# A change to a kernel

A Trainium2 kernel in raw Bass. Each change is traced through the code before it is run; then its result is given, and at the end why.

## The inputs

From the reference program:

~~~python
kernel_name = 'mk_decoder_postln_d2_seqx_r8_e9dd71'
~~~

The reference program's inputs, by name, type and shape:

~~~text
x: float32 [4, 256, 256]
ctx_1024: float32 [4, 256, 128]
fside_BxSx2_0: float32 [4, 256, 2]
L0_attn_Wq: float32 [256, 1024]
L0_attn_Wk: float32 [256, 1024]
L0_attn_Wv: float32 [256, 2048]
L0_attn_Wg: float32 [256, 2048]
L0_attn_Ws: float32 [256, 1024]
L0_attn_Wo: float32 [2048, 256]
L0_attn_g_norm_weight: float32 [128]
L0_xattn_in_proj_w: float32 [256, 128]
L0_xattn_conv_w: float32 [256, 4]
L0_xattn_conv_b: float32 [256]
L0_xattn_x_proj_w: float32 [40, 256]
L0_xattn_dt_proj_w: float32 [256, 8]
L0_xattn_dt_proj_b: float32 [256]
L0_xattn_A_log: float32 [256, 16]
L0_xattn_D: float32 [256]
L0_ffn_w_router: float32 [64, 256]
L0_ffn_wg: float32 [64, 256, 176]
L0_ffn_wv: float32 [64, 256, 176]
L0_ffn_wo: float32 [64, 176, 256]
L0_ffn_swg: float32 [256, 176]
L0_ffn_swv: float32 [256, 176]
L0_ffn_swo: float32 [176, 256]
L1_attn_wq: float32 [256, 256]
L1_attn_bq: float32 [256]
L1_attn_wk: float32 [256, 256]
L1_attn_bk: float32 [256]
L1_attn_wv: float32 [256, 256]
L1_attn_bv: float32 [256]
L1_attn_wo: float32 [256, 256]
L1_attn_bo: float32 [256]
L1_xattn_Wq: float32 [256, 256]
L1_xattn_Wkv: float32 [128, 512]
L1_xattn_Wout: float32 [256, 256]
L1_xattn_bout: float32 [256]
L1_ffn_c_fc: float32 [256, 1024]
L1_ffn_c_proj: float32 [256, 1024]
~~~

## The kernel

This version passes the check below. Parts that the changes do not touch are left out, as marked.

~~~python
import itertools
from contextlib import ExitStack
import numpy as np
import concourse.bass as bass
from concourse import mybir
F32 = mybir.dt.float32
BF16 = mybir.dt.bfloat16
ALU = mybir.AluOpType
ACT = mybir.ActivationFunctionType
AX = mybir.AxisListType
P = 128
B, T, D = 4, 256, 256
TOK = B * T
TILES = TOK // P
# ... lines 15 to 21 left out
ET = DI // P
XD = DR + 2 * DS
E, TOPK, F = 64, 6, 176
# ... lines 25 to 27 left out
NJ = 4
OVER = TOK * TOPK // P
NBLK = E + OVER
COLS = NBLK + NJ
FIXED = E // NJ
RING = 2
RANKS = 8
CHUNK = TOPK // 2
# ... lines 36 to 40 left out
XH, XD_H = 32, 8
XPAIRS = XH // 2
SLOT = 64
Q_PARTS, K_PARTS = (0, 0, 1, 0, 1, 2), (0, 1, 0, 2, 1, 0)
SHIFT = 6 * XD_H
GH = P // (2 * XD_H)
# ... lines 47 to 50 left out
STEPS = ITEMS // 2
# ... lines 52 to 104 left out
ACT_STATS = (0, 1)
# ... lines 106 to 113 left out
def at(i, per, c):
    return i * per + c
def build(nc, a, out):
    with ExitStack() as ctx:
        mem = [ctx]
        def sb(name, shape, dt=F32):
            return mem[-1].enter_context(nc.sbuf_tensor(name, shape, dt))
        def sem(name):
            return ctx.enter_context(nc.semaphore(name))
        ps = ctx.enter_context(nc.psum_tensor("ps", [P, 8, 512], F32))
        PJ, AB, X, Y = 0, 2, 4, 6
# ... lines 125 to 132 left out
        row_sum = sb("row_sum", [P, len(ACT_STATS)])
        row_off = sb("row_off", [P, len(ACT_STATS)])
# ... lines 135 to 159 left out
        on = sb("on", [P, TILES * 2, DV])
# ... lines 161 to 220 left out
        iota = sb("iota", [P, P])
# ... lines 222 to 237 left out
        slot_blk = sb("slot_blk", [P, TILES, TOPK])
        slot_row = sb("slot_row", [P, TILES, TOPK])
# ... lines 240 to 244 left out
        tok_of = sb("tok_of", [P, COLS], U32)
        tok_cur = sb("tok_cur", [P, NJ], U32)
        tok_code = sb("tok_code", [P, TILES, TOPK])
        spare = sb("spare", [P, COLS])
        row_of = sb("row_of", [P, COLS], U32)
        row_cur = sb("row_cur", [P, NJ], U32)
        row_last = sb("row_last", [P, NJ], U32)
        pick = sb("pick", [P, TOPK, E])
        pick_w = sb("pick_w", [P, TILES, TOPK])
# ... lines 254 to 258 left out
        row_hot = sb("row_hot", [P, 2, TOPK, P])
        blk_hot = sb("blk_hot", [P, 2, TOPK, COLS])
        code_f, tok_f = blk_hot[:, 0, 0], blk_hot[:, 0, 1]
# ... lines 262 to 272 left out
        l_bo = sb("l_bo", [P, D])
        head_mask = sb("head_mask", [P, KVW])
        loop_mem = ExitStack()
# ... lines 276 to 282 stand in the diff
        xg = sb("xg", [P, NJ, D])
        xgT = sb("xgT", [P, NJ, KD * P])
        sh_gv = sb("sh_gv", [P, KD, 2 * F])
# ... lines 286 to 289 left out
        lqT = sb("lqT", [P, KD, TOK])
# ... lines 291 to 326 left out
        f_rmax = sb("f_rmax", [P, 4])
        f_back = sb("f_back", [P, 4])
        ksT = sb("ksT", [P, XPAIRS, TOK], BF16)
        mem.pop()
        last_mem.close()
        x_dram = nc.dram_tensor("x_dram", (TOK, D), F32).ap()
        y_dram = nc.dram_tensor("y_dram", (RANKS * TOK + NJ * P, D), F32).ap()
        shift_dram = nc.dram_tensor("shift_dram", (HALVES, 3, 32 * P), BF16).ap()
        x_dbl_dram = nc.dram_tensor("x_dbl_dram", (XD, TOK), F32).ap()
        x_loaded = sem("x_loaded")
        const_loaded = sem("const_loaded")
        const_set = sem("const_set")
        qks_loaded = sem("qks_loaded")
# ... lines 340 to 399 left out
        act_stats = sem("act_stats")
        moe_consts = sem("moe_consts")
        route_mm = sem("route_mm")
# ... lines 403 to 408 stand in the diff
        gather_due = sem("gather_due")
        x_stored = sem("x_stored")
        gathered = [sem(f"gathered{j}") for j in range(NJ)]
        w_loaded = [sem(f"w_loaded{j}") for j in range(NJ)]
        y_stored = [sem(f"y_stored{j}") for j in range(NJ)]
# ... lines 414 to 423 left out
        down_copied = sem("down_copied")
# ... lines 425 to 476 left out
        def bank(n, a=0, b=512):
            return ps[:, n, a:b]
# ... lines 479 to 484 left out
        def _(sp):
# ... lines 486 to 543 left out
            sp.dma_start(x_bo[:], a["x_bo"].to_broadcast([P, D])).then_inc(layer_loaded, 16)
            def load_block(e, j, gv, dn):
                sp.dma_start(gv, a["w_gv"][bass.ds(e, 1)].rearrange("a p k n -> (a p) k n")).then_inc(w_loaded[j], 16)
                sp.dma_start(dn, a["w_dn"][bass.ds(e, 1)].rearrange("a p k n -> (a p) k n")).then_inc(w_loaded[j], 16)
# ... lines 548 to 558 left out
            sp.dma_start(l_bkv[:], a["l_bkv"].to_broadcast([P, 2 * D])).then_inc(layer_loaded, 16)
            sp.dma_start(l_bo[:], a["l_bo"].to_broadcast([P, D])).then_inc(layer_loaded, 16)
            with sp.Fori(0, FIXED // RING - 1) as d:
                for r in range(RING):
                    for j in range(NJ):
                        sp.wait_ge(down_copied, at(d * RING + r, NJ, j + 1) + TILES)
# ... lines 565 to 570 left out
            with sp.Fori(FIXED, used) as i:
                for j in range(NJ):
                    e = sp.value_load(expert_row[0:1, bass.ds(i * NJ + (j - E), 1)], min_val=0, max_val=E - 1)
                    buf = bass.ds((i & 1) * NJ + j, 1)
                    sp.wait_ge(down_copied, at(i - RING, NJ, j + 1) + TILES)
# ... lines 576 to 583 left out
            for j in range(NJ):
                sp.wait_ge(y_stored[j], at(used, 16, 0))
                sp.sem_inc(load_due, 1)
            by_token = y_dram[0:RANKS * TOK, :].rearrange("(q e) d -> q (e d)", e=RANKS)
            for c in range(2 * TILES):
                if c >= 4:
                    sp.wait_ge(combined, B + CHUNK * (c - 3))
                first = (1 + CHUNK * (c % 2)) * D
# ... lines 592 to 612 left out
        def _(pe):
# ... lines 614 to 836 left out
            def shared_up(tiles):
                for t in tiles:
                    if t >= NJ:
                        pe.wait_ge(down_copied, t - NJ + 1)
# ... lines 841 to 850 left out
            for t in range(TILES):
                for q in range(t + 1):
                    last = mm(ps[:, X + 1, t * E:(t + 1) * E], ones_bf[:] if q < t else tri_bf[:], chosen_bf[:, q, :],
                              start=(q == 0), stop=(q == t))
            for t in range(TILES):
                last = mm(ps[:, Y, 0:E], ones_bf[:], chosen_bf[:, t, :], start=(t == 0), stop=(t == TILES - 1))
            last.then_inc(route_mm, 1)
            shared_down(range(NJ))
# ... lines 859 to 866 stand in the diff
                    last.then_inc(hot_used, 1)
            pe.wait_ge(route_vec, 4)
            nc.tensor.transpose(ps[0:1, Y, 0:P], blk_expert[:], ident[:]).then_inc(route_mm, 1)
# ... lines 870 to 875 left out
            def group(i, gv, dn):
                def up_g(j):
                    pe.wait_ge(xgT_copied, at(i, NJ, j + 1))
                    pe.wait_ge(w_loaded[j], at(i, 32, 32))
                    pe.wait_ge(down_copied, at(i, NJ, j + 1) + TILES - NJ)
                    gate_up(2 * j + 1, lambda k: xgT[:, j, k * P:(k + 1) * P], lambda k: gv(j, k))
                def turn_up(j):
                    turn_hid(i * NJ + (j + TILES), j, 2 * j + 1)
                for j in range(NJ):
                    up_g(j)
                    if j >= 2:
                        turn_up(j - 2)
                for j in range(NJ):
                    down(i * NJ + (j + TILES), j, 2 * j + 1, lambda f: dn(j, f))
                    turn_g(i + 1, j)
                    if j + 2 < NJ:
                        turn_up(j + 2)
            pe.wait_ge(down_copied, TILES)
# ... lines 894 to 896 left out
            with pe.Fori(0, FIXED // RING) as d:
                for r in range(RING):
                    group(d * RING + r, lambda j, k: w_gv[:, r * NJ + j, k, :], lambda j, f: w_dn[0:FH, r * NJ + j, f, :])
            used = used_groups(pe)
            with pe.Fori(FIXED, used) as i:
                group(i, lambda j, k: w_gv[:, bass.ds((i & 1) * NJ + j, 1), k, :].rearrange("p a n -> p (a n)"),
                      lambda j, f: w_dn[0:FH, bass.ds((i & 1) * NJ + j, 1), f, :].rearrange("p a n -> p (a n)"))
            def copy_x_wait(n):
                pe.wait_ge(xT_copied, 4 * TURN[f"x{n}"] + 4)
            pe.wait_ge(down_copied, at(used, NJ, 0) + TILES)
# ... lines 907 to 1072 left out
            def rows(r):
# ... lines 1074 to 1076 left out
                first = unit_banks("rows", r)
# ... lines 1078 to 1084 left out
            def turn_shift(u):
                pe.wait_ge(shift_split, 5 * (u + 1))
                first = unit_banks("shift", u)
# ... lines 1088 to 1115 left out
            def sort_heads(n, part_of):
                if part_of == 0:
                    pe.wait_ge(raw_copied, 2 * n + 2)
                first = unit_banks("divide", n)
# ... lines 1120 to 1223 left out
        def _(pool):
            nc.gpsimd.memset(x_pad[:, :, :, 0:DC - 1], 0.0).then_inc(pool_set, 1)
            G = nc.gpsimd
            pool.wait_ge(scan_consts, 48)
            for e in range(ET):
                pool.wait_ge(u_ready, e + 1)
                G.tensor_scalar(y[:, e], u[:, e], s_cols[:, e, DC + 2:DC + 3], None, ALU.mult).then_inc(pool_set, 1)
            pool.wait_ge(pool_set, 3)
            def drive_of(m):
# ... lines 1233 to 1236 left out
                G.tensor_tensor(drive_buf(m), du[:, e], b_row[:, n % 2], ALU.mult).then_inc(drive_ready, 1)
            def read_of(m, last_scan):
# ... lines 1239 to 1241 left out
                G.tensor_tensor(state_of(m), state_of(m), c_row[:, n % 2], ALU.mult).then_inc(read_out, 1)
# ... lines 1243 to 1245 left out
                G.tensor_tensor(y[:, e], y[:, e], state_of(m), ALU.add).then_inc(y_added, 1)
# ... lines 1247 to 1252 left out
            for e in range(ET):
                pool.wait_ge(softplus_step, 4 + 2 * e)
                G.tensor_tensor(du[:, e], delta[:, e], u[:, e], ALU.mult).then_inc(pool_set, 1)
# ... lines 1256 to 1264 left out
            G.memset(ones_bf[:], 1.0).then_inc(pool_set, 1)
            G.memset(k_st[:, :, :, SHIFT:SHIFT + 3], 1.0).then_inc(pool_set, 1)
            G.memset(k_st[:, :, :, SHIFT + 3:SLOT], 0.0).then_inc(pool_set, 1)
            pool.wait_ge(layer_loaded, 128)
            pi = float(np.pi)
            for half, freq in enumerate((1.0, 0.01)):
                for n in range(2):
                    out = ang[:, :, n, half::2]
                    G.tensor_scalar(out, pos[:], freq, (0.5 * pi, 0.0)[n], ALU.mult, ALU.add).then_inc(angle, 1)
            pool.wait_ge(angle, 4)
            G.tensor_scalar(turns[:], ang[:], 0.5 / pi, ROUND, ALU.mult, ALU.add).then_inc(angle, 1)
            pool.wait_ge(angle, 5)
            G.tensor_scalar(turns[:], turns[:], -ROUND, -2.0 * pi, ALU.add, ALU.mult).then_inc(angle, 1)
            pool.wait_ge(angle, 6)
            G.tensor_tensor(ang[:], ang[:], turns[:], ALU.add).then_inc(angle, 1)
            pool.wait_ge(angle, 7)
            in_pi = 3.1415925
            G.tensor_scalar(ang[:], ang[:], in_pi, -in_pi, ALU.min, ALU.max).then_inc(angle, 1)
            pool.wait_ge(route_vec, 5)
            pool.wait_ge(x_stored, 16)
# ... lines 1285 to 1292 stand in the diff
            for i in range(FIXED):
                for j in range(NJ):
                    pool.wait_ge(xg_turned, NJ * i + j + 1)
                    gather(j, tok_of[:, NJ * (i + 1) + j:NJ * (i + 1) + j + 1])
                    if i == 1 and j == 0:
# ... lines 1298 to 1304 stand in the diff
                    pool.wait_ge(gathered[j], at(i, 16, 16))
                    pool.sem_inc(gather_due, 1)
                    pool.wait_ge(y_stored[j], at(i, 16, -16))
                    pool.sem_inc(gather_due, 1)
                G.tensor_copy(tok_cur[:], tok_of[:, bass.ds(i * NJ + NJ, NJ)]).then_inc(tok_picked, 1)
                pool.wait_ge(tok_picked, at(i, 1, 1 - FIXED))
                pool.sem_inc(gather_due, 1)
                G.tensor_copy(row_cur[:], row_of[:, bass.ds(i * NJ - NJ, NJ)]).then_inc(row_picked, 1)
                pool.wait_ge(row_picked, at(i, 1, 1 - FIXED))
                for j in range(NJ):
                    pool.sem_inc(gather_due, 1)
                    pool.wait_ge(xg_turned, at(i, NJ, j + 1))
                    pool.sem_inc(gather_due, 1)
# ... lines 1318 to 1330 stand in the diff
                    G.tensor_tensor(r, r, bias[:].unsqueeze(1).to_broadcast([P, 2, D]), ALU.add).then_inc(bias_added, 1)
            pool.wait_ge(x_turned, 4 * TURN["x2"] + 4)
            pool.wait_ge(elu_done, 8)
            add_bias(l_bo)
            G.memset(q_st[:, 0:6, :, SHIFT:SLOT], 0.0).then_inc(pool_set, 1)
            pool.wait_ge(bias_added, B)
            pool.wait_ge(attended, TILES)
            G.memset(v_cols[:], 0.0).then_inc(pool_set, 1)
            G.memset(q_st[:, 6:8, :, SHIFT:SLOT], 0.0).then_inc(pool_set, 1)
            pool.wait_ge(pool_set, 11)
            for s in range(2):
                den = QUAD // 2 + XD_H * s
                G.memset(v_cols[:, s, :, :, den:den + XD_H], 1.0).then_inc(pool_set, 1)
# ... lines 1344 to 1348 left out
            def place_v(s):
                b, half, first = s % STEPS // 2, s % 2, s // STEPS * (GH * XD_H) + 4 * XD_H * (s % 2)
                pool.wait_ge(pv_ready, s + 1)
                G.tensor_copy(v_cols[:, half, :, :, XD_H * half:XD_H * (half + 1)],
                              x_v[:, 2 * b:2 * b + 2, first:first + 4 * XD_H].rearrange("p t (h d) -> p t h d", h=4)
                              ).then_inc(v_placed, 1)
            def split_shift(u):
# ... lines 1356 to 1359 left out
                G.tensor_scalar(parts[:, 0], row_max[:, c], -1.0, None, ALU.mult).then_inc(shift_split, 1)
                pool.wait_ge(shift_split, n + 1)
                G.tensor_tensor(row_max[:, c], row_max[:, c], parts[:, 0], ALU.add).then_inc(shift_split, 1)
                pool.wait_ge(shift_split, n + 2)
                G.tensor_scalar(parts[:, 1], row_max[:, c], -1.0, None, ALU.mult).then_inc(shift_split, 1)
                pool.wait_ge(shift_split, n + 3)
                G.tensor_tensor(row_max[:, c], row_max[:, c], parts[:, 1], ALU.add).then_inc(shift_split, 1)
                pool.wait_ge(shift_split, n + 4)
                G.tensor_scalar(parts[:, 2], row_max[:, c], -1.0, None, ALU.mult).then_inc(shift_split, 1)
# ... lines 1369 to 1390 left out
        def _(act):
            def f(out, in_, func, **kw):
                return nc.scalar.activation(out, in_, func, **kw)
            def copy_qk(i, pieces):
                for n in pieces:
                    act.wait_ge(proj_ready, at(i, 14, n + 1))
                    dst = (qT, kT)[n // 2]
                    f(dst[:, (n % 2) * 512:(n % 2) * 512 + 512], bank(PJ + n % 2), ACT.Copy).then_inc(qk_copied, 1)
# ... lines 1399 to 1402 left out
            def log_sums(i):
# ... lines 1404 to 1406 left out
                f(zT[:], zT[:], ACT.Exp, scale=-1.0).then_inc(zi_ready, 1)
            def rms(i):
# ... lines 1409 to 1411 left out
                f(rstd[:], log_ms[:], ACT.Exp, scale=-0.5).then_inc(rstd_ready, 1)
            def decay_at(i, slot):
# ... lines 1414 to 1421 left out
                f(decay[:, e].rearrange("p (b t) -> p b t", b=B)[:, :, 1:T],
                  delta[:, e].rearrange("p (b t) -> p b t", b=B)[:, :, 1:T], ACT.Exp,
                  scale=a_neg[:, e, n:n + 1]).then_inc(decay_ready, 1)
            def copy_inner_rows():
                for half in range(2):
                    act.wait_ge(scan_mm, 4 + half + 1)
                    f(x_dbl[:, half * 512:(half + 1) * 512], ps[0:XD, AB + half, :], ACT.Copy).then_inc(x_dbl_copied, 1)
            def softplus_parts(e):
                for half in range(2):
                    c = slice(half * 512, (half + 1) * 512)
                    act.wait_ge(scan_mm, 6 + 2 * e + half + 1)
                    f(delta[:, e, c], bank(AB + half), ACT.Relu, bias=s_cols[:, e, DC + 1:DC + 2]).then_inc(scan_act, 1)
                    f(conv[:, e, c], bank(AB + half), ACT.Abs, bias=s_cols[:, e, DC + 1:DC + 2]).then_inc(scan_act, 1)
            def step(i, last_pair):
                for n in range(2):
                    act.wait_ge(e_turned, at(i, 2, n + 1))
                    f(e_tok[:, 4 * n:4 * n + 4, :].rearrange("p a b -> p (a b)"), bank(X + n),
                      ACT.Copy).then_inc(e_copied, 1)
                def values_and_gate(t):
                    act.wait_ge(proj_ready, at(i, 14, 7 + t))
                    f(v[:, t, :], bank(PJ + t % 2, 0, 256), ACT.Copy)
                    f(th[:, t, :], bank(PJ + t % 2, 256, 512), ACT.Tanh, scale=0.5).then_inc(tanh_ready, 1)
# ... lines 1444 to 1456 left out
                f(slot_exp[:], okn[:], ACT.Exp, scale=DK ** -0.5).then_inc(slots_exp, 1)
# ... lines 1458 to 1466 left out
                if i == 0:
                    act.wait_ge(scan_act, 12)
                    f(conv, conv, ACT.Exp, scale=-1.0).then_inc(scan_act, 1)
                for b in range(B):
                    act.wait_ge(o_ready, at(i, 4, b + 1))
                    f(sq_of(b).rearrange("p a b -> p (a b)"), bank(X + b), ACT.Square).then_inc(squares_ready, 1)
# ... lines 1473 to 1482 left out
                for b in range(B):
# ... lines 1484 to 1488 left out
                    f(oT[:, :, 2 * b * P:(2 * b + 2) * P], bank(AB + b % 2).rearrange("p (h t) -> p h t", h=2), ACT.Copy,
                      scale=gn_half[:]).then_inc(oT_copied, 1)
# ... lines 1491 to 1493 left out
            for e in range(ET):
                for half in range(2):
                    act.wait_ge(scan_mm, 2 * e + half + 1)
                    f(x_pad[:, e, 2 * half:2 * half + 2, DC - 1:DC - 1 + T],
                      bank(X + 2 * e + half).rearrange("p (b t) -> p b t", b=2), ACT.Copy).then_inc(inner_copied, 1)
            def conv_tanh(e):
                act.wait_ge(conv_step, 4 * e + 4)
                f(aux[:, e], conv[:, e], ACT.Tanh, scale=0.5).then_inc(scan_act, 1)
# ... lines 1502 to 1516 left out
            def norm_scale(n, loaded=False):
# ... lines 1518 to 1520 left out
                f(ln_var[:], moments[:, :, 1], ACT.Ln, bias=eps_col[:]).then_inc(ln_scale, 1)
                act.wait_ge(ln_scale, 2 * n + 1)
                f(ln_rstd[:], ln_var[:], ACT.Exp, scale=-0.5).then_inc(ln_scale, 1)
            def copy_xT(n):
                for b in range(B):
                    act.wait_ge(x_turned, 4 * TURN[f"x{n}"] + b + 1)
                    f(xT[:, :, b * 256:(b + 1) * 256], bank(b).rearrange("p (k t) -> p k t", k=KD),
                      ACT.Copy).then_inc(xT_copied, 1)
            def copy_keys(tiles):
                for t in tiles:
                    act.wait_ge(xproj_ready, t + 1)
                    f(x_v[:, t, :], bank(t % 4, 256, 512), ACT.Copy)
                    f(key_f32[:, t, :], bank(t % 4, 0, 256), ACT.Copy).then_inc(xv_copied, 1)
# ... lines 1534 to 1546 stand in the diff
            copy_keys(range(4))
            for b in range(B):
                act.wait_ge(normed, 2 * b + 2)
                f(th[:, 2 * b:2 * b + 2, :], xres[:, 2 * b:2 * b + 2, :], ACT.Tanh, scale=0.5).then_inc(tanh_ready, 1)
# ... lines 1551 to 1556 left out
            for t in range(TILES):
                last = f(prob[:, t, :], score[:, t, 0:E], ACT.Exp, accum_out=score_sum[:, t:t + 1])
            last.then_inc(route_act, 1)
            def scale_probs():
                act.wait_ge(route_act, 1)
                act.wait_ge(route_vec, 3)
                for t in range(TILES):
                    last = f(score[:, t, 0:E], prob[:, t, :], ACT.Copy, scale=score_sum[:, t:t + 1])
                last.then_inc(route_act, 1)
            def g_tanh_of(n, j, bk):
                act.wait_ge(gv_ready, n + 1)
                f(g_th[:, j, :], ps[:, bk, 0:F], ACT.Tanh, scale=0.5).then_inc(g_tanh, 1)
# ... lines 1569 to 1578 stand in the diff
                    f(expert_row[:], ps[0:1, Y, 0:P], ACT.Copy).then_inc(route_act, 1)
                else:
                    scale_probs()
                for j in range(NJ):
                    hidT_of(r * NJ + j, j, j)
# ... lines 1584 to 1589 stand in the diff
                    act.wait_ge(gv_ready, at(i, NJ, j + 1) + TILES - NJ)
                f(xgT[:, j, :], ps[:, 2 * j, 0:KD * P], ACT.Copy).then_inc(xgT_copied, 1)
            def group(i, side=None):
                for j in range(NJ):
                    g_tanh_of(i * NJ + (j + TILES), j, 2 * j + 1)
                    if side and j == 1:
                        side(0)
                    if j >= 2:
                        hidT_of(i * NJ + (j - 2 + TILES), j - 2, 2 * (j - 2) + 1)
                for j in range(NJ):
                    if j + 2 < NJ:
                        hidT_of(i * NJ + (j + 2 + TILES), j + 2, 2 * (j + 2) + 1)
                    xgT_of(i + 1, j, False)
                    if side and j:
                        side(j)
            def cast_key(j, q):
                if q == 0 and j:
                    act.wait_ge(part_rest, j)
                elif q == 0:
                    act.wait_ge(rotated, 2 * TILES)
                t = slice(2 * q, 2 * q + 2)
                last = f(key_part[:, j, t], key_f32[:, t], ACT.Copy)
                if q == B - 1:
                    last.then_inc(part_cast, 1)
            def stack_key(slot_n, q):
# ... lines 1615 to 1617 left out
                last = f(k_st[:, t, :, slot_n * XD_H:(slot_n + 1) * XD_H],
                         key_part[:, K_PARTS[slot_n], t].rearrange("p t (h d) -> p t h d", h=XH), ACT.Copy)
# ... lines 1620 to 1623 left out
            for i in range(FIXED):
                if i in (8, 10, 12):
                    group(i, lambda q: cast_key(i // 2 - 4, q))
# ... lines 1627 to 1632 left out
            def last_hqT(half):
# ... lines 1634 to 1636 left out
                f(hid_q[:, 2 + t % 2, c], ps[:, 4 + (t + half) % 2, :].bitcast(BF16)[:, c],
                  ACT.Copy).then_inc(hqT_copied, 1)
            def hqT_of(t):
# ... lines 1640 to 1642 left out
                f(hid_q[:, 2 + t % 2], ps[:, 4 + t % 2, :].bitcast(BF16), ACT.Copy).then_inc(hqT_copied, 1)
            def copy_key(n, bk):
                act.wait_ge(heads_turned, n + 1)
                f(ksT[:, n], bank(bk).bitcast(BF16), ACT.Copy).then_inc(ksT_copied, 1)
# ... lines 1647 to 1649 left out
            def scale_tiles(n, lo, hi):
                act.wait_ge(ln_moments, n + 1)
                f(ln_var[:, lo:hi], moments[:, lo:hi, 1], ACT.Ln, bias=eps_col[:]).then_inc(ln_scale, 1)
                act.wait_ge(ln_scale, 2 * n + 1)
                f(ln_rstd[:, lo:hi], ln_var[:, lo:hi], ACT.Exp, scale=-0.5).then_inc(ln_scale, 1)
            def split_q(b):
                c = slice((b % 2) * 256, (b % 2) * 256 + 256)
                for m in range(KD):
# ... lines 1658 to 1661 left out
                    f(lq_low[:, m, c], src, ACT.Relu, scale=-1.0, bias=l_bq[:, 1, m:m + 1]).then_inc(elu_split, 1)
                    f(lqT[:, m, b * 256:(b + 1) * 256], src, ACT.Relu, bias=l_bq[:, 0, m:m + 1]).then_inc(elu_split, 1)
                    act.wait_ge(elu_split, 4 * b + 2 * m + 1)
                    f(lq_low[:, m, c], lq_low[:, m, c], ACT.Exp, scale=-1.0).then_inc(elu_exp, 1)
            def exp_k(t):
                act.wait_ge(lkv_added, 2 * t + 1)
                f(lk_low[:, t, :], lk[:, t, :], ACT.Relu, scale=-1.0).then_inc(act_step, 1)
                act.wait_ge(act_step, ACT_STEPS + t + 1)
                f(lk_low[:, t, :], lk_low[:, t, :], ACT.Exp, scale=-1.0).then_inc(k_exp, 1)
            def copy_turned(n, b, bk):
                act.wait_ge(x_turned, 4 * TURN[n] + b + 1)
                f(xT[:, :, b * 256:(b + 1) * 256], bank(bk).rearrange("p (k t) -> p k t", k=KD),
                  ACT.Copy).then_inc(xT_copied, 1)
# ... lines 1675 to 1680 left out
            def cast_query(b, j):
# ... lines 1682 to 1687 left out
                first = Q_PARTS.index(j) * XD_H
                f(q_st[:, r, :, first:first + XD_H], q_rot[:, r].rearrange("p t (h d) -> p t h d", h=XH),
                  ACT.Copy).then_inc(part_cast, 1)
            def size_of(w, n):
                act.wait_ge(layer_loaded, 272)
                f((q_in, q_out)[n][:].rearrange("p a b -> p (a b)"), w[:].rearrange("p a b -> p (a b)"), ACT.Abs,
                  accum_out=f_sum[:, n:n + 1]).then_inc(ternary, 1)
# ... lines 1695 to 1698 left out
            f(l_bq[:, 1], l_bq[:, 0], ACT.Copy, scale=-1.0).then_inc(act_step, 1)
            act.wait_ge(act_step, ACT_STEPS)
            def copy_added(b):
                act.wait_ge(x_turned, 4 * TURN["x2"] + b + 1)
                f(xT[:, :, b * 256:(b + 1) * 256], bank(0).rearrange("p (k t) -> p k t", k=KD), ACT.Copy).then_inc(xT_copied, 1)
# ... lines 1704 to 1734 left out
            for n in range(XPAIRS):
                act.wait_ge(heads_turned, XPAIRS + n + 1)
                f(qsT[:, n], bank(n % 2).bitcast(BF16), ACT.Copy).then_inc(qsT_copied, 1)
            def probs(n):
                act.wait_ge(cols_ready, n + 1)
                for h in range(2):
                    f(probT[:, 2 * (n % 4) + h].rearrange("p k n -> p (k n)"), bank(COL_BANKS[(2 * n + h) % 3]),
                      ACT.Exp, scale=XD_H ** -0.5).then_inc(prob_ready, 1)
            def keep_raw(b):
# ... lines 1744 to 1746 left out
                f(att_raw[:, b % RAW], bank(2, 0, 256), ACT.Copy).then_inc(raw_copied, 1)
# ... lines 1748 to 1754 left out
            def copy_last(b):
                act.wait_ge(x_turned, 4 * TURN["x4"] + b + 1)
                f(xT[:, :, b * 256:(b + 1) * 256], bank(4 + b).rearrange("p (k t) -> p k t", k=KD),
                  ACT.Copy).then_inc(xT_copied, 1)
            def cast(b, j):
# ... lines 1760 to 1764 left out
                f(x_part[:, j, :, c], xT[:, :, c], ACT.Copy).then_inc(part_cast, 1)
            def relu(t):
# ... lines 1767 to 1769 left out
                f(hid_r[:, t % 2], pair(2 * (t % 2)), ACT.Relu, scale=f_scale[:, 0:1]).then_inc(h_relu, 1)
            def squared(t):
# ... lines 1772 to 1774 left out
                f(hid_f[:, t % 2], hid_r[:, t % 2], ACT.Square).then_inc(h_relu, 1)
# ... lines 1776 to 1814 left out
        def _(dve):
# ... lines 1816 to 1873 left out
            def step(i, last_pair):
# ... lines 1875 to 1896 left out
                V.tensor_reduce(okmax[:], turned, AX.X, ALU.max).then_inc(vec_step, 1)
# ... lines 1898 to 1902 left out
                V.tensor_reduce(sums, slot_exp[:], AX.X, ALU.add).then_inc(vec_step, 1)
# ... lines 1904 to 1924 left out
                for b in range(B):
                    dve.wait_ge(squares_ready, at(i, 4, b + 1))
                    V.tensor_reduce(ss[:, 4 * b:4 * b + 4], sq_of(b), AX.X, ALU.add).then_inc(squares_read, 1)
# ... lines 1928 to 1941 left out
                def add_mixed(b):
# ... lines 1943 to 1946 left out
                    V.tensor_tensor(r, r, bank(X + b % 2), ALU.add).then_inc(mixed_added, 1)
# ... lines 1948 to 2052 left out
            then(V.tensor_scalar(chosen[:], score_rest[:, :, 0:E], 9.0, None, ALU.is_equal))
# ... lines 2054 to 2056 left out
            then(V.scalar_tensor_tensor(out=place[:], in0=chosen[:], scalar=FAR,
                                        in1=far_base[:].unsqueeze(1).to_broadcast([P, TILES, E]), op0=ALU.mult, op1=ALU.add))
# ... lines 2059 to 2068 left out
            ranks = bank(X + 1).rearrange("p (t e) -> p t e", t=TILES)
            then(V.scalar_tensor_tensor(out=score_rest[:, :, 0:E], in0=ranks, scalar=P - 0.5,
                                        in1=over_gap[:].unsqueeze(1).to_broadcast([P, TILES, E]), op0=ALU.is_gt, op1=ALU.mult))
# ... lines 2072 to 2076 left out
            then(V.tensor_scalar(slot[:], place8[:, :, 0:TOPK], -1.0, None, ALU.add))
            then(V.tensor_scalar(slot_blk[:], slot[:], 1.0 / P, -0.498, ALU.mult, ALU.add))
            then(V.tensor_scalar(slot_blk[:], slot_blk[:], ROUND, None, ALU.add))
            then(V.tensor_scalar(slot_blk[:], slot_blk[:], -ROUND, None, ALU.add))
            then(V.scalar_tensor_tensor(out=slot_row[:], in0=slot_blk[:], scalar=-float(P), in1=slot[:], op0=ALU.mult,
                                        op1=ALU.add))
            for t in range(TILES):
                if t >= 2:
                    dve.wait_ge(hot_used, t - 1)
                else:
# ... lines 2087 to 2096 stand in the diff
            then(V.tensor_reduce(blk_expert[:], late[:], AX.X, ALU.add))
            V.tensor_scalar(blk_expert[:], blk_expert[:], E - 1.0, None, ALU.min).then_inc(route_vec, 1)
            dve.wait_ge(hot_used, TILES)
            V.tensor_copy(code_f, ps[:, Y + 1, 0:COLS])
            then(V.tensor_scalar(tok_f, ps[:, Y + 1, 0:COLS], -0.5 * (TOPK + 1), 1.0 / RANKS, ALU.add, ALU.mult))
# ... lines 2102 to 2109 left out
            then(V.scalar_tensor_tensor(out=spare[:], in0=code_f, scalar=0.0, in1=spare[:], op0=ALU.is_equal, op1=ALU.mult))
            V.tensor_tensor(row_of[:], code_f, spare[:], ALU.add).then_inc(rows_placed, 1)
            def rotate(src, dst, prods, tiles, n, size):
# ... lines 2113 to 2115 left out
                for turn in range(2):
                    for two in range(2):
                        w = cos_sin[:, tiles, turn ^ two, :].unsqueeze(2).to_broadcast(shape)
# ... lines 2119 to 2137 left out
            def stack(slot_n, q):
                if q == 0:
                    dve.wait_ge(part_cast, 3)
                t = slice(2 * q, 2 * q + 2)
                last = V.tensor_copy(k_st[:, t, :, slot_n * XD_H:(slot_n + 1) * XD_H],
# ... lines 2143 to 2158 stand in the diff
                    then(V.tensor_tensor(pick[:], place[:, t, :].unsqueeze(1).to_broadcast(wide),
                                         place8[:, t, 0:TOPK].unsqueeze(2).to_broadcast(wide), ALU.is_equal))
                elif q == 1:
                    then(V.tensor_tensor(pick[:], pick[:], score[:, t, 0:E].unsqueeze(1).to_broadcast(wide), ALU.mult))
                elif q == 2:
                    then(V.tensor_reduce(pick_w[:, t, :], pick[:], AX.X, ALU.add))
            def add_shared(q):
                if q == 0:
                    dve.wait_ge(x_stored, 16)
                    dve.wait_ge(down_copied, TILES)
                r = xres[:, 2 * q:2 * q + 2, :]
                V.tensor_tensor(r, r, y_sh[:, 2 * q:2 * q + 2, :], ALU.add).then_inc(combined, 1)
            def side_work(i, q):
                pick_weights(i - TILES, q)
                if i == 8:
                    add_shared(q)
                elif i in (9, 11):
                    rest((i - 9) // 2, q)
# ... lines 2177 to 2186 stand in the diff
            for n in range(1, EARLY_KEYS, 2):
                dve.wait_ge(heads_turned, n + 1)
                V.tensor_copy(ksT[:, n], bank(n % 8).bitcast(BF16)).then_inc(keys_moved, 1)
# ... lines 2190 to 2212 left out
            def add_row(n):
                t, k = n // TOPK, n % TOPK
# ... lines 2215 to 2220 left out
                if k == TOPK - 1:
                    dve.wait_ge(combined, B + n + 1)
                    stats_of(t, 2)
            def mask_state(b):
                dve.wait_ge(kv_ready, LINEAR["kv", b])
                V.tensor_tensor(kv[:, KD * b:KD * b + KD, :],
                                bank(3).rearrange("p (m n) -> p m n", m=KD)[:, :, 0:KVW],
                                head_mask[:].unsqueeze(1).to_broadcast([P, KD, KVW]), ALU.mult).then_inc(kv_masked, 1)
# ... lines 2229 to 2257 left out
            def stack_query(b, j):
                dve.wait_ge(part_cast, QCAST[b, j])
                first = Q_PARTS.index(j)
# ... lines 2261 to 2359 left out
            def keep_shift(u):
                first = unit_banks("shift", u)
                if u >= 2:
                    dve.wait_ge(shift_stored, 16 * (u - 1))
                V.tensor_copy(shT[:, u % 2], bank(first).bitcast(BF16)[0:32, 0:3 * P]).then_inc(unit_free, 1)
            def invert(n):
                then(V.reciprocal(x_den[:, n % 2], bank(unit_banks("divide", n) + 1, 0, 256)))
            def divide(n):
                g, first = n // 2, unit_banks("divide", n)
# ... lines 2369 to 2393 left out
            def largest(t):
                c = slice(t % 4, t % 4 + 1)
                dve.wait_ge(h_relu, 2 * t + 1)
                V.tensor_reduce(f_rmax[:, c], hid_r[:, t % 2], AX.X, ALU.max).then_inc(h_max, 1)
# ... lines 2398 to 2450 left out
def host_layout(inp):
    g = {k: np.asarray(v) for k, v in inp.items()}
    x = g["x"].reshape(TOK, D)
# ... lines 2454 to 2457 left out
    t = np.triu(np.ones((P, P), np.float32))
    col = {n: g["L0_xattn_" + n].reshape(ET, P, -1) for n in ("conv_w", "conv_b", "dt_proj_b", "D", "A_log")}
    out = dict(
        x_tok=x.reshape(TILES, P, D).transpose(1, 0, 2), xT=kp(x.T),
        wqks=np.concatenate([q, k, s], 3).transpose(2, 0, 1, 3), wvg=np.concatenate([v, w], 3).transpose(2, 0, 1, 3),
        wo=g["L0_attn_Wo"].reshape(PAIRS, 2, DV, D).transpose(0, 2, 1, 3),
        gnorm=g["L0_attn_g_norm_weight"].reshape(P, 1),
        ident=np.eye(P, dtype=np.float32), tri=np.concatenate([t, np.ones((P, P), np.float32), t], 1),
        ctxT=g["ctx_1024"].reshape(TOK, CTX).T, w_in=g["L0_xattn_in_proj_w"].T, xp_w=kp(g["L0_xattn_x_proj_w"].T),
        dt_w=g["L0_xattn_dt_proj_w"].T,
        s_cols=np.concatenate([col[n] for n in ("conv_w", "conv_b", "dt_proj_b", "D")], 2).transpose(1, 0, 2),
        a_log=col["A_log"].transpose(1, 0, 2),
    )
    def ffn(gate, value, down):
        lead = gate.shape[:-2]
        gv = np.concatenate([gate, value], -1).reshape(*lead, KD, P, 2 * F)
        return np.moveaxis(gv, -3, -2), np.moveaxis(down.reshape(*lead, 2, FH, D), -3, -2)
    out["w_router"] = kp(g["L0_ffn_w_router"].T)
    out["w_gv"], rows = ffn(g["L0_ffn_wg"], g["L0_ffn_wv"], g["L0_ffn_wo"])
    out["w_dn"] = np.concatenate([rows, np.zeros((E, FP - FH, 2, D), np.float32)], 1)
    out["sh_gv"], out["sh_dn"] = ffn(g["L0_ffn_swg"], g["L0_ffn_swv"], g["L0_ffn_swo"])
    bf16 = mybir.dt.np(BF16)
    out["iota"] = np.tile(np.arange(P, dtype=np.float32), (P, 1))
    out["tok_id"] = np.arange(TOK, dtype=np.float32).reshape(TILES, P).T
    out["tok_code"] = (RANKS * np.arange(TOK, dtype=np.float32).reshape(TILES, P).T[:, :, None]
                       + np.arange(1, TOPK + 1, dtype=np.float32))
    out["spare"] = RANKS * TOK + np.arange(P, dtype=np.float32)[:, None] + P * (np.arange(COLS, dtype=np.float32) % NJ)
    out["tri_bf"] = np.triu(np.ones((P, P), np.float32), 1).astype(bf16)
    out["l_wq"], out["l_wo"] = kp(g["L1_attn_wq"].T), kp(g["L1_attn_wo"].T)
    out["l_wkv"] = np.concatenate([kp(g["L1_attn_wk"].T), kp(g["L1_attn_wv"].T)], 2)
    out["l_bq"] = g["L1_attn_bq"].reshape(KD, P).T
    out["l_bkv"] = np.concatenate([g["L1_attn_bk"], g["L1_attn_bv"]]).reshape(1, 2 * D)
    out["l_bo"] = g["L1_attn_bo"].reshape(1, D)
    same = np.arange(P)[:, None] // (P // LB)
    out["head_mask"] = np.concatenate([same == same.T, same == np.arange(LB)], 1).astype(np.float32)
    head_sel = np.zeros((4, 2, 2, XD_H, 2, 2, 4, XD_H), np.float32)
    for quad, half, s, d in itertools.product(range(4), range(2), range(2), range(XD_H)):
# ... lines 2495 to 2498 left out
    out["pos"] = kp(g["fside_BxSx2_0"].reshape(TOK, 2))
    out["ident_bf"] = np.eye(P, dtype=np.float32).astype(bf16)
    out["f_in"], out["f_out"] = kp(g["L1_ffn_c_fc"]), kp(g["L1_ffn_c_proj"].T)
    return {n: np.ascontiguousarray(m) for n, m in out.items()}
def kernel(**inputs):
# ... lines 2504 to 2507 left out
    args = {name[3:]: nc.dram_tensor(name, m.shape, mybir.dt.from_np(m.dtype), kind="ExternalInput").ap()
            for name, m in arrays.items()}
    out = nc.dram_tensor("out", (B, T, D), F32, kind="ExternalOutput").ap()
    build(nc, args, out)
    return run_bass_kernel_spmd(nc, [arrays], core_ids=[0]).results[0]["out"]
~~~

## The check

Each version is built for the chip and then run in the instruction-level simulator with its race detector on. The run must end, and the outputs must be finite and agree with the reference within bounds. A version can fail by a data race, a semaphore race, a deadlock, NaN or inf, wrong values, a read of memory that it has not written, or a refusal by the build. The simulator fills memory that was never written with NaN and refuses most reads of bytes that still belong to an earlier tile.

## Change 1, to the kernel above

~~~diff
--- before.py
+++ after.py
@@ -276,7 +276,7 @@
         mem.append(loop_mem)
         w_gv = sb("w_gv", [P, RING * NJ, KD, 2 * F])
         w_dn = sb("w_dn", [FP, RING * NJ, 2, D])
-        y_out = sb("y_out", [P, NJ, D])
+        y_out = sb("y_out", [P, 2, NJ, D])
         g_th = sb("g_th", [P, NJ, F])
         hid = sb("hid", [P, NJ, F])
         hidT = sb("hidT", [FH, NJ, 2 * P])
@@ -403,6 +403,7 @@
         route_vec = sem("route_vec")
         route_act = sem("route_act")
         hot_ready = sem("hot_ready")
+        hot_scaled = sem("hot_scaled")
         hot_used = sem("hot_used")
         tok_picked = sem("tok_picked")
         load_due = sem("load_due")
@@ -859,8 +860,7 @@
             shared_up(range(NJ, TILES))
             for n in range(TILES * TOPK):
                 t, k = n // TOPK, n % TOPK
-                if k == 0:
-                    pe.wait_ge(hot_ready, t + 1)
+                pe.wait_ge(hot_scaled, n + 1)
                 last = mm(ps[:, Y + 1, 0:COLS], row_hot[:, t % 2, k, :], blk_hot[:, t % 2, k, :], start=(n == 0),
                           stop=(n == TILES * TOPK - 1))
                 if k == TOPK - 1:
@@ -1285,8 +1285,8 @@
             def gather(j, col):
                 G.indirect_dma_start(xg[:, j, :], None, x_dram, bass.IndirectOffsetOnAxis(ap=col, axis=0)
                                      ).then_inc(gathered[j], 16)
-            def scatter(j, col):
-                G.indirect_dma_start(y_dram, bass.IndirectOffsetOnAxis(ap=col, axis=0), y_out[:, j, :], None
+            def scatter(half, j, col):
+                G.indirect_dma_start(y_dram, bass.IndirectOffsetOnAxis(ap=col, axis=0), y_out[:, half, j, :], None
                                      ).then_inc(y_stored[j], 16)
             for j in range(NJ):
                 gather(j, tok_of[:, j:j + 1])
@@ -1298,7 +1298,7 @@
                         pool.wait_ge(rows_placed, 1)
                     if i:
                         pool.wait_ge(down_copied, NJ * (i - 1) + j + 1 + TILES)
-                        scatter(j, row_of[:, NJ * (i - 1) + j:NJ * (i - 1) + j + 1])
+                        scatter(i % 2, j, row_of[:, NJ * (i - 1) + j:NJ * (i - 1) + j + 1])
             used = used_groups(pool)
             with pool.Fori(FIXED, used) as i:
                 for j in range(NJ):
@@ -1318,13 +1318,13 @@
                     gather(j, tok_cur[:, j:j + 1])
                     pool.wait_ge(down_copied, at(i, NJ, j + 1 - NJ + TILES))
                     pool.sem_inc(gather_due, 1)
-                    scatter(j, row_cur[:, j:j + 1])
+                    scatter(0, j, row_cur[:, j:j + 1])
             G.tensor_copy(row_last[:], row_of[:, bass.ds(used * NJ - NJ, NJ)]).then_inc(last_picked, 1)
             pool.wait_ge(last_picked, 1)
             for j in range(NJ):
                 pool.wait_ge(down_copied, at(used, NJ, j + 1 - NJ + TILES))
                 pool.sem_inc(gather_due, 1)
-                scatter(j, row_last[:, j:j + 1])
+                scatter(0, j, row_last[:, j:j + 1])
             def add_bias(bias):
                 for b in range(B):
                     r = xres[:, 2 * b:2 * b + 2, :]
@@ -1534,13 +1534,13 @@
             def row_stats():
                 act.wait_ge(y_turned, 1)
                 for k, t in enumerate(ACT_STATS):
-                    f(y_out[:, k, :], bank(X, t * D, t * D + D), ACT.Copy, accum_out=row_sum[:, k:k + 1]).then_inc(act_stats, 1)
+                    f(y_out[:, 0, k, :], bank(X, t * D, t * D + D), ACT.Copy, accum_out=row_sum[:, k:k + 1]).then_inc(act_stats, 1)
                 act.wait_ge(act_stats, 2)
                 f(row_off[:], row_sum[:], ACT.Copy, scale=-1.0 / (16 * D)).then_inc(act_stats, 1)
                 f(moments[:, 0:2, 0], row_sum[:], ACT.Copy, scale=1.0 / D).then_inc(act_stats, 1)
                 act.wait_ge(act_stats, 4)
                 for k, t in enumerate(ACT_STATS):
-                    f(y_out[:, 2 + k, :], bank(X, t * D, t * D + D), ACT.Square, scale=1.0 / 16, bias=row_off[:, k:k + 1],
+                    f(y_out[:, 0, 2 + k, :], bank(X, t * D, t * D + D), ACT.Square, scale=1.0 / 16, bias=row_off[:, k:k + 1],
                       accum_out=moments[:, t, 1:2]).then_inc(act_stats, 1)
                 act.wait_ge(act_stats, 6)
             norm_scale(0)
@@ -1569,10 +1569,17 @@
             def hidT_of(n, j, bk):
                 act.wait_ge(hid_turned, n + 1)
                 f(hidT[:, j, :], ps[0:FH, bk, 0:2 * P], ACT.Copy).then_inc(hidT_copied, 1)
+            def scale_hot(t):
+                act.wait_ge(hot_ready, t + 1)
+                for k in range(TOPK):
+                    f(blk_hot[:, t % 2, k, :], blk_hot[:, t % 2, k, :], ACT.Copy, scale=tok_code[:, t, k:k + 1]
+                      ).then_inc(hot_scaled, 1)
             for r in range(TILES // NJ):
                 for j in range(NJ):
                     g_tanh_of(r * NJ + j, j, j)
                 if r:
+                    for t in range(1, TILES):
+                        scale_hot(t)
                     act.wait_ge(angle, 8)
                     f(cos_sin[:], ang[:], ACT.Sin).then_inc(cos_sin_ready, 1)
                     act.wait_ge(route_mm, 3)
@@ -1584,6 +1591,8 @@
                 for j in range(NJ):
                     act.wait_ge(down_ready, r * NJ + j + 1)
                     f(y_sh[:, r * NJ + j, :], ps[:, j, 256:512], ACT.Copy, scale=0.5).then_inc(down_copied, 1)
+                if r == 0:
+                    scale_hot(0)
             def xgT_of(i, j, first):
                 act.wait_ge(xg_turned, at(i, NJ, j + 1))
                 if not first:
@@ -2087,10 +2096,9 @@
                     dve.wait_ge(route_act, 2)
                 V.tensor_tensor(row_hot[:, t % 2], iota[:].unsqueeze(1).to_broadcast([P, TOPK, P]),
                                 slot_row[:, t, :].unsqueeze(2).to_broadcast([P, TOPK, P]), ALU.is_equal)
-                for k in range(TOPK):
-                    last = V.tensor_scalar(blk_hot[:, t % 2, k, :], iota[:, 0:COLS], slot_blk[:, t, k:k + 1],
-                                           tok_code[:, t, k:k + 1], ALU.is_equal, ALU.mult)
-                last.then_inc(hot_ready, 1)
+                V.tensor_tensor(blk_hot[:, t % 2], iota[:, 0:COLS].unsqueeze(1).to_broadcast([P, TOPK, COLS]),
+                                slot_blk[:, t, :].unsqueeze(2).to_broadcast([P, TOPK, COLS]),
+                                ALU.is_equal).then_inc(hot_ready, 1)
                 if t in (1, 3):
                     hidden(NJ + t // 2, t // 2, t // 2)
             then(V.tensor_scalar(late[:], blk_end[:], tok_id[:, 0:1], None, ALU.is_le))
@@ -2143,16 +2151,18 @@
                                      key_part[:, K_PARTS[slot_n], t].rearrange("p t (h d) -> p t h d", h=XH))
                 if q == B - 1:
                     last.then_inc(stacked, 1)
-            def group(i, first=False, side=None):
+            def group(i, half=None, side=None):
                 for j in range(NJ):
                     hidden(i * NJ + (j + TILES), j, 2 * j + 1)
                 for j in range(NJ):
                     if side:
                         side(j)
                     dve.wait_ge(down_ready, i * NJ + (j + TILES + 1))
-                    if not first:
+                    if half is None:
                         dve.wait_ge(y_stored[j], at(i, 16, 0))
-                    V.tensor_scalar(y_out[:, j, :], ps[:, 2 * j + 1, 256:512], 0.5, None, ALU.mult).then_inc(down_copied, 1)
+                    elif i > 1:
+                        dve.wait_ge(y_stored[j], at(i, 16, -16))
+                    V.tensor_scalar(y_out[:, half or 0, j, :], ps[:, 2 * j + 1, 256:512], 0.5, None, ALU.mult).then_inc(down_copied, 1)
             def pick_weights(t, q):
                 wide = [P, TOPK, E]
                 if q == 0:
@@ -2177,10 +2187,10 @@
                 elif i > 12:
                     stack(i - 13, q)
             for i in range(TILES):
-                group(i, i == 0)
+                group(i, (i + 1) % 2)
                 rotate_key(i)
             for i in range(TILES, FIXED):
-                group(i, side=lambda q: side_work(i, q))
+                group(i, (i + 1) % 2, lambda q: side_work(i, q))
             with dve.Fori(FIXED, used_groups(dve)) as i:
                 group(i)
             dve.wait_ge(combined, B)
~~~

### Trace

Step 1. The hunks, in order.
- `y_out` becomes `[P, 2, NJ, D]`: 4 KiB more per partition.
- New semaphore `hot_scaled`.
- PE: `wait_ge(hot_ready, t + 1)` at k == 0 becomes `wait_ge(hot_scaled, n + 1)` before each of the 48 matmuls.
- Pool: `scatter(half, j, col)`; half is `i % 2` in the fixed loop and 0 in the dynamic loop and the tail.
- ACT `row_stats`: scratch moves to `y_out[:, 0, ...]`.
- ACT: `scale_hot(t)` multiplies `blk_hot[:, t % 2, k]` in place by `tok_code`; tile 0 runs at the end of r = 0, tiles 1 to 7 after the four gate tanhs of r = 1.
- DVE: six `tensor_scalar` become one `tensor_tensor` is_equal that increments `hot_ready`.
- DVE `group(i, half, side)`: fixed groups wait `y_stored[j] >= 16(i-1)` for i > 1, where 16i was awaited; the copy goes to the chosen half. The callers pass `(i + 1) % 2`.

Step 2. `blk_hot` values and operands. COLS = 64 + 48 + 4 = 116, within iota's 128 columns. Both inputs broadcast to [P, 6, 116], and the output is `blk_hot[:, t % 2]` of the same shape, in the form `row_hot` already uses. ACT Copy with a [P, 1] scale gives 0 or the token code, the same value as before. Both sides are SBUF and fp32. `tok_code` is not printed as awaited on ACT, but the unchanged producer DVE read it before, and ACT comes after DVE through `hot_ready`. Whether DVE's own wait for those constants precedes this point is in a left-out part.

Step 3. Does PE still see `row_hot`? Its DVE write has no increment. The following `tensor_tensor` on the same engine increments `hot_ready`, ACT waits for it, and PE waits for ACT. The Trainium skill's PSUM page describes the VectorE queue as strict FIFO, so the later instruction's completion covers the earlier one. Reuse: DVE at t = 2 waits `hot_used >= 1`, which PE gives after n = 5. That matmul needed `hot_scaled >= 6`, so ACT has finished slot 0. At t = 7 the wait is 6, covering tile 5. After the loop `hot_used >= 8` guards `code_f` and `tok_f` in slot 0. Ordered.

Step 4. Can the new ACT position form a cycle? `scale_hot(0)` follows `down_ready` 1 to 4, which PE gives in `shared_down(range(NJ))`, ahead of the hot matmuls. ACT then runs `g_tanh_of` 4 to 7, which need `gv_ready` up to 8 from `shared_up(range(NJ, TILES))`; that also precedes the matmuls, and its `down_copied` 1 to 4 come before `scale_hot(0)`.
DVE t = 0 and t = 1 need no `hot_used`. `hidden(4)` after t = 1 needs gate tanh 4, which ACT reaches after `hot_ready >= 1`. DVE t = 3 needs `hot_used >= 2`, so it needs `scale_hot(1)`, which sits after the gate tanhs and needs only `hot_ready >= 2`. `hidden(5)` has its tanh already. Tile 7 needs `hot_used >= 6`, all fed by ACT. ACT's `route_mm >= 3` comes after all scaling, as PE's transpose comes after all matmuls. No cycle appears in the printed lines.

Step 5. Halves of `y_out`. FIXED = 64 // 4 = 16. Group 0 writes half 1, group 1 half 0, group 15 half 0. Pool at i = 1 scatters group 0 with half 1; at i = 2 group 1 with half 0; at i = 15 group 14 with half 1. Group 15 is scattered at dynamic i = 16, with half 0. All dynamic groups use half 0. The indices agree. `half or 0` gives 0 for None, and `elif i > 1` is never evaluated on a loop register, because None takes the first branch.

Step 6. Dynamic waits. DVE group 16 waits `y_stored[j] >= 256`, which is 16 scatters, groups 0 to 15. Pool at i = 16 waits 240 when exactly 15 scatters on that semaphore have been issued, so every increment is required. Both are exact totals.

Step 7. Fixed waits. What does DVE group 2's `y_stored[j] >= 16` stand for? It must mean that group 0's scatter has finished reading half... which is half 1 for group 0, and group 2 writes half (2 + 1) % 2 = 1, so the intended scatter is the right one. The question is whether another scatter can feed the count.
Pool issues group 1's scatter at i = 2 after `xg_turned >= 8 + j + 1` and `down_copied >= 4 + j + 1 + 8`. The latter comes from DVE group 1. At i = 1 neither branch of the new code waits, so that copy no longer requires `y_stored >= 16`. `turn_g(2, j)` on PE follows `down(1, j)` and does not involve the stores. Pool's fixed loop has no `y_stored` wait. Hence scatters 0 and 1 for the same j can both be in flight on `y_stored[j]`.

Step 8. Is group 1's scatter perhaps ordered after DVE group 2's wait? DVE reaches that wait through `hidden(8 + ...)` and `down_ready >= 8 + 8 + j + 1`; Pool's scatter depends on neither. Nothing places it after the wait. So, unless DVE already knows scatter 0 complete by another way, `>= 16` can be met by some of scatter 0's sixteen increments and some of scatter 1's. The Trainium skill's DMA page says each of the 16 engines posts its own +1, that the engines finish independently, and that two DMAs in flight on one semaphore can make a wait for the first pass early. Issue from the same Pool queue does not by itself repair this.

Step 9. Does a later trip differ? At i = 8 DVE waits 112 for groups 0 to 6; group 7's scatter needs only group 7's copy, which needed 96, groups 0 to 5. Groups 6 and 7 overlap. At i = 15 DVE waits 224 while groups 13 and 14 overlap. The old wait, 16i before copy i, kept one scatter in flight, because the next could be issued only after that copy. The change removes exactly that; if the count is ambiguous, the overwrite of a half still being read would be a data race behind it.

Step 10. Remaining places. `row_stats` writes half 0 long before group 1 does, with the shared tiles between. Space: 4 KiB of growth; the total cannot be formed from the printed lines. Other users of `y_out` would be in left-out lines. PSUM banks are unchanged: group j's down result stays in bank 2j + 1, and `down_copied` is still raised once per copy.

Step 11. Weighing. The indices, the hot scaling and the engine order hold. The likely fault is the intermediate wait `y_stored[j] >= 16(i-1)` with two scatters outstanding on one semaphore, first at i = 2. If it exists, it exists by ordering, whatever the timing, so a race detector should meet it at the wait, ahead of the `y_out` overwrite it would permit. The expectation is a semaphore race; the doubt is whether the detector treats scatters of one Pool queue as ordered.

Verdict before the run: it fails with a semaphore race (chance of passing: 14 in 100).

### Result

The version failed with a data race.

~~~text
RaceCondition: Single-core race (core 0)
WRITE(y_dram) without proper synchronization with prior op WRITE(y_dram) that updates y_stored0 to 16, but this WRITE only waited on y_stored0 >= 0. Both are SDMA packets (numbered per (queue, engine) ring, over the whole run, in the order their producers registered them): prior is packet #9 on SWDGE queue 0 (qPoolDynamic) engine 13; current is packet #17 on SWDGE queue 0 (qPoolDynamic) engine 13: same ring (engine 13), but no packet from #9 up to (not including) #17 carries DMB or WB, and a bit on the later packet itself orders nothing before it. Remedy: DMB or WB on the earlier packet (or on [cut]
Prior Instruction I-5420 :  PL DMACopy out=[dt.float32@y_dram_set:[[256, 8704], [1, 256]]] in=[dt.float32@y_out_set+1024:[[2048, 128], [1, 256]], dt.uint32@row_of_set:[[116, 128], [1, 1]], R[Pool_last_index_5418]] queue=qPoolDynamic mode=Copy oob_is_err=True cce_op=AluOpType.bypass single_packet=False ant_dge_precooked=False  update:S[y_stored0]+=16
Current Instruction I-5452 :  PL DMACopy out=[dt.float32@y_dram_set:[[256, 8704], [1, 256]]] in=[dt.float32@y_out_set:[[2048, 128], [1, 256]], dt.uint32@row_of_set+4:[[116, 128], [1, 1]], R[Pool_last_index_5450]] queue=qPoolDynamic mode=Copy oob_is_err=True cce_op=AluOpType.bypass single_packet=False ant_dge_precooked=False  update:S[y_stored0]+=16
~~~

## Trying a fix

Steps 7 and 8 found the overlap of two scatters, but the message meets it at another place: both writes go to `y_dram`. The prior one reads `y_out` at +1024 (half 1) with the first `row_of` column, group 0; the current one reads half 0 with column 4, group 1. Both have j = 0 and raise `y_stored0`; the later waited only for 0. Unused slots likely carry `spare` rows, which repeat with column modulo NJ, so columns 0 and 4 can share rows. Formerly group 1's copy awaited 16 before its scatter; the new DVE wait starts at i = 2. The Remedy text is cut. Let Pool await the preceding scatter itself.

~~~diff
--- before.py
+++ after.py
@@ -1299,5 +1299,9 @@
                     if i:
                         pool.wait_ge(down_copied, NJ * (i - 1) + j + 1 + TILES)
+                        if i > 1:
+                            pool.wait_ge(y_stored[j], 16 * (i - 1))
                         scatter(i % 2, j, row_of[:, NJ * (i - 1) + j:NJ * (i - 1) + j + 1])
+            for j in range(NJ):
+                pool.wait_ge(y_stored[j], 16 * (FIXED - 1))
             used = used_groups(pool)
             with pool.Fori(FIXED, used) as i:
~~~

At fixed i, Pool awaits 16(i-1), exactly the scatters already issued for that j, so the next write to `y_dram` follows them. DVE's equal count then cannot be met by group i-1, whose increments come after the counted ones. The wait for 240 after the fixed loop is the same count that Pool awaits at i = 16. Both `y_out` halves stay. No cycle arises, since the awaited stores are already issued. The remaining risk is a later fault in left-out users of shifted memory. Chance of passing: 80 in 100.

The patched version passed the check.

The run confirms a version with both `y_out` halves and the new DVE waits; it was not run on a chip. The fixed-loop wait cures the row collision. It gives up overlap of two scatters of one j, and while Pool waits, its following gathers wait too. The wait for 240 was not tested alone.

## Why change 1 failed

The rule that decides the case is that one ring does not order two writes; it is in the message and in the Trainium skill's DMA page. `row_of` adds `spare` where `code_f` is 0, so the shared rows of j = 0 are 8192 to 8319. The message names all of `y_dram` and no row; that the rows collide rests on the printed lines for `spare` and `row_of`, and on blocks with unused slots. Before the change, `y_stored[j]` at 16i before copy i protected them.

On a chip these colliding writes are harmless. Real codes, `RANKS` times the token plus 1 to 6, are distinct, and the printed reader `by_token` stops at `RANKS * TOK`. Not run on a chip.

The trace in hindsight. Steps 7 to 9 found the removed ordering, but followed it only to the count and to the source `y_out`. No step visited the destination. Step 5 wrote "The indices agree" after checking halves alone. The printed line `P * (np.arange(COLS, dtype=np.float32) % NJ)` and the addition of `spare` show the write-write pair before any run.

Step 11 ranked a semaphore race first. The message reports a data race at a Pool write instead, so that run does not settle the count. Scatter 1 is ordered neither after DVE's wait nor after scatter 0's increments; but the trace did not ask whether DVE already knew those increments through PE, which awaits later gathers of the same Pool queue. In the patched version Pool's wait orders scatter i - 1 after the counted increments. The doubt in step 11, that one Pool queue might count as ordered, is answered by the message for their writes: one ring does not order them.

To carry over. When a change lets two scatters be in flight where one was, check their destination rows, padding rows included, as well as the source buffer and the semaphore count. Doubling the source does not separate the destinations.
